# Block-local multi-head attention followed by a routed expert feed-forward network

A Trainium2 kernel in raw Bass, and a series of changes to it. Each change is traced through the code, then its result is given.

The kernel runs 32 token tiles of 128 rows through one software-pipelined loop, `for it in range(FIRST, LAST + 1)`, in which different tiles are at the stages of transpose, query/key product, scores, softmax, projection, norm and dispatch. A second walk, `walk_slots(body3)`, then runs the expert feed-forward over routed slots. Each engine has its own instruction stream inside `nc.Block()`, and streams are ordered only by semaphores such as `wlo_done`, `xl_done`, `st_done` and `w1l_done`. Operands of `product` are kept as a high and a low part, and it adds three terms of them in PSUM. The sync queue loads inputs and builds the stacked buffers `qs` and `ks`, the scalar engine writes high parts and exponentials, and the vector engine writes low parts, maxima and norms.

## The inputs

The reference program's inputs, by name, type and shape:

~~~text
L0_attn_x: float32 [2, 2048, 256]
L0_attn_W_attn: float32 [256, 768]
L0_attn_b_attn: float32 [768]
L0_attn_W_proj: float32 [256, 256]
L0_attn_b_proj: float32 [256]
L0_ffn_Wr: float32 [8, 256]
L0_ffn_W1: float32 [8, 256, 1024]
L0_ffn_b1: float32 [8, 1024]
L0_ffn_Wo: float32 [1024, 256]
L0_ffn_bo: float32 [256]
L0_ffn_gamma: float32 [256]
L0_ffn_beta: float32 [256]
~~~

## The kernel

This version passes the check below. Parts that the changes do not touch are left out, as marked.

~~~python
import concourse.bass as bass
from concourse import mybir
from contextlib import ExitStack
def attention_then_routed_ffn(
    nc: bass.Bass,
    x: bass.AP,
    w_attn: bass.AP,
    b_attn: bass.AP,
    w_proj: bass.AP,
    b_proj: bass.AP,
    w_router: bass.AP,
    w1: bass.AP,
    b1: bass.AP,
    w_out: bass.AP,
    b_out: bass.AP,
    gamma: bass.AP,
    beta: bass.AP,
    out: bass.AP,
):
    f32, f16, bf16 = mybir.dt.float32, mybir.dt.float16, mybir.dt.bfloat16
    i32 = mybir.dt.int32
    ALU = mybir.AluOpType
    ACT = mybir.ActivationFunctionType
    AX = mybir.AxisListType
    P = 128
    B, T, C = x.shape
    E, _, I = w1.shape
    N = B * T
    HEADS = 16
    HD = C // HEADS
    BLK = 64
    SCALE = float(HD) ** -0.5
    TILES = N // P
    SEQ = T // P
    CC = C // P
    PAIRS = HEADS // 2
    STRIPS = PAIRS // CC
    UNITS_T = CC * 2
    STACK = 3 * HD
    MROWS = STACK + BLK
    ALIGNED = 2 * STACK
    LEAD = 4
    VRING = 4
    VW = 3 * HD
    IC = I // P
    HALF = P // 2
    MIXED = E // 2
    SLOT_TILES = TILES + MIXED
    ENTRIES = TILES + 2 * MIXED
    SOURCES = 3 * E
    WHOLE = (N - E * (P - 1)) // P
    REGION = N + P
    SLOTS = E * REGION + E * P
    W_UP = 64.0
    W_DOWN = 1.0 / W_UP
    DEN = 1.0 / 256
    EPS_OUTER, EPS_FFN = 1e-5, 1e-12
    ONE, MASKED = 32768.0, -65504.0
    SHUT = -1e30
    ROW = C + 1
    NO_TOKEN = 1 << 20
    UNITS = E * CC
# ... lines 63 to 66 left out
    slots = nc.dram_tensor("slots", [SLOTS, ROW], f32, kind="Internal").ap()
    qk_s = nc.dram_tensor("qk_s", [2, TILES // 2, P, 3, CC, 2 * P], f16, kind="Internal").ap()
    PARTS = ((0, 0, 1), (0, 1, 0))
    def wait(eng, sem, count):
        if not isinstance(count, int) or count > 0:
            eng.wait_ge(sem, count)
    ctx = ExitStack()
    with ctx:
        def sb(name, shape, dt):
            return ctx.enter_context(nc.sbuf_tensor(name, shape, dt))
        def sem(name):
            return ctx.enter_context(nc.semaphore(name))
# ... lines 79 to 112 left out
        XRING = 9
# ... lines 114 to 183 left out
        def room_table(at, shape):
            a, b = shape
            return room_t[:, at:at + a * b].rearrange("p (a b) -> p a b", b=b)
# ... lines 187 to 211 left out
        ps = ctx.enter_context(nc.psum_tensor("ps", [P, 8, 512], f32))
        def ps_x(t):
            return ps[:, 0 if t >= LEAD else 4 + t % 2, 0:CC * P].rearrange("p (k t) -> p k t", k=CC)
        def ps_qk(t):
            return ps[:, 6 if t < LEAD and t % 2 else 0, :].rearrange("p (w m t) -> p w m t", w=2, m=CC)
# ... lines 217 to 239 left out
        vtop_ld = [sem(f"vtop_ld{k}") for k in range(2)]
        vlow_ld = [sem(f"vlow_ld{k}") for k in range(2)]
        w1_ld = [sem(f"w1_ld{k}") for k in range(2)]
        fill_st, pad_st = sem("fill_st"), sem("pad_st")
        disp_st = [sem(f"disp_st{k}") for k in range(2)]
        consts_done, consts_step, masks_done, zeros_done, less_step = sem("consts_done"), sem("consts_step"), sem("masks_done"), sem("zeros_done"), sem("less_step")
        ident_done, bqk_clear = sem("ident_done"), sem("bqk_clear")
        last_done = sem("last_done")
        window_done = [sem(f"window_done{k}") for k in range(2)]
        whi_done, wlo_done = sem("whi_done"), sem("wlo_done")
        centre_step, turned_out, bias_done, lb_done = sem("centre_step"), sem("turned_out"), sem("bias_done"), sem("lb_done")
        setupT_done, setupT_out = sem("setupT_done"), sem("setupT_out")
        xT_done, xh_done, xl_done = sem("xT_done"), sem("xh_done"), sem("xl_done")
        qk_done, qkh_done, qkl_done = sem("qk_done"), sem("qkh_done"), sem("qkl_done")
        v_done, v_out = sem("v_done"), sem("v_out")
        s_done, mx_done, mxT_done, mxT_out = sem("s_done"), sem("mx_done"), sem("mxT_done"), sem("mxT_out")
        st_done, exp_done, pv_done = sem("st_done"), sem("exp_done"), sem("pv_done")
        rden_done, rdenh_done, rdenp_done, rdenT_done, rdenT_out, att_done = sem("rden_done"), sem("rdenh_done"), sem("rdenp_done"), sem("rdenT_done"), sem("rdenT_out"), sem("att_done")
        ah_done, al_done = sem("ah_done"), sem("al_done")
# ... lines 259 to 279 left out
        QK_LOADS, ATTN_LOADS, SMALL_LOADS, FFN_LOADS = 2, 3, 2, 4
        QK_STORES, ROW_STORES = 6, 3
        N_CONSTS = 1
        def apart(eng):
            eng.wait_ge(attn_w_ld, 16 * ATTN_LOADS)
        def a_tile(t):
            return 0 <= t < TILES
        def upto(t):
            return min(t + 1, TILES)
        FIRST, LAST = -LEAD, TILES + 2
        def unit(step):
            return step % CC, step // CC, 2 * (step % CC) + step // CC
        def stack_loads(g):
            return sum(4 + 2 * (n > 0) for n in range(g % 2, g + 1, 2))
        def turned(it):
            if it < 0:
                return range(min(it + LEAD + (it > FIRST), LEAD), min(it + LEAD + 2, LEAD))
            return range(it + LEAD, min(it + LEAD + 1, TILES))
        WO_AT, WO_PIECES = 8, 4
        def wo_piece(it):
            n = it - WO_AT
            return slice(n * IC // WO_PIECES, (n + 1) * IC // WO_PIECES) if 0 <= n < WO_PIECES else None
        def first_block(t, b):
            return b == 0 and t % SEQ == 0
        def walk_slots(body):
            last = SLOT_TILES - 1
            for j in range(-2, last + 3):
                body(j, j % 2, j + 2 <= last, 0 <= j + 1 <= last, 0 <= j <= last, 0 <= j - 1 <= last, 0 <= j - 2 <= last)
        def entries(t):
            return [t] if t < TILES else [2 * t - TILES, 2 * t - TILES + 1]
        def landed(t):
            return sum(len(entries(n)) for n in range(t % 2, t + 1, 2))
        block = ctx.enter_context(nc.Block())
        @block.sync
        def _(sp):
            sp.dma_start(xin[0], x_rows[0]).then_inc(xin_ld[0], 16)
            w_attn_in = w_attn.rearrange("(k p) n -> p k n", p=P)
            sp.dma_start(wa_in[:, :, 0:2 * C], w_attn_in[:, :, 0:2 * C]).then_inc(qk_w_ld, 16)
            sp.dma_start(bqk_in[:, :], b_attn[0:2 * C].unsqueeze(0)).then_inc(qk_w_ld, 16)
            for k in range(1, 3):
                sp.dma_start(xin[k], x_rows[k]).then_inc(xin_ld[k], 16)
            sp.dma_start(wa_in[:, :, 2 * C:3 * C], w_attn_in[:, :, 2 * C:3 * C]).then_inc(v_w_ld, 16)
            sp.dma_start(bv[:, :], b_attn[2 * C:3 * C].unsqueeze(0).broadcast_to([P, C])).then_inc(attn_w_ld, 16)
            sp.dma_start(wp_in, w_proj.rearrange("(k p) n -> p k n", p=P)).then_inc(attn_w_ld, 16)
            sp.dma_start(bp[:, :], b_proj.unsqueeze(0).broadcast_to([P, C])).then_inc(attn_w_ld, 16)
            def constant_rows(k):
                sp.dma_start(qs[k][1:ALIGNED:2, :, :],
                             ident_w[0:STACK, :].unsqueeze(1).broadcast_to([STACK, HEADS, 2 * P])).then_inc(rows_st[k], 16)
                sp.dma_start(qs[k][ALIGNED:MROWS, :, :],
                             ident_w[STACK:BLK, :].unsqueeze(1).broadcast_to([BLK - STACK, HEADS, 2 * P]))\
                    .then_inc(rows_st[k], 16)
                sp.dma_start(ks[k][1:ALIGNED:2, :, :, :].rearrange("p b h n -> p (b h) n"),
                             mask_w[STACK:ALIGNED, :].unsqueeze(1).broadcast_to([ALIGNED - STACK, 2 * HEADS, 2 * P]))\
                    .then_inc(rows_st[k], 16)
            sp.wait_ge(zeros_done, 1)
            sp.wait_ge(masks_done, 1)
            constant_rows(0)
            def stack_sources(g):
                return (qk_s[w, g].rearrange("(h d) j m n -> (d j) h m n", d=HD) for w in range(2))
            def windows(g, m, new):
                k = g % 2
                dst = ks[k][0:ALIGNED:2, 0, :, :].rearrange("r (h m) n -> r h m n", m=CC)[:, :, m, :]
                sp.dma_start(dst[:, :, BLK:2 * P], new[:, :, m, 0:2 * P - BLK]).then_inc(stack_ld[k], 16)
                if g > 0:
                    prev = qk_s[1, g - 1].rearrange("(h d) j m n -> (d j) h m n", d=HD)
                    sp.dma_start(dst[:, :, 0:BLK], prev[:, :, m, 2 * P - BLK:2 * P]).then_inc(stack_ld[k], 16)
            def stacks_begin(g):
                k = g % 2
                sp.wait_ge(qk_st[k], 16 * QK_STORES * (g // 2 + 1))
                wait(sp, st_done, 4 * (2 * g - 2))
                q, new = stack_sources(g)
                sp.dma_start(qs[k][0:ALIGNED:2, :, :].rearrange("r (h m) n -> r h (m n)", m=CC),
                             q.rearrange("r h m n -> r h (m n)")).then_inc(stack_ld[k], 16)
                windows(g, 0, new)
            def stacks_end(g):
                k = g % 2
                q, new = stack_sources(g)
                windows(g, 1, new)
                sp.dma_start(ks[k][0:ALIGNED:2, 1, :, :].rearrange("r (h m) n -> r h (m n)", m=CC),
                             new.rearrange("r h m n -> r h (m n)")).then_inc(stack_ld[k], 16)
            for it in range(FIRST, LAST + 1):
                m = it
# ... lines 362 to 367 left out
                        wait(sp, pv_done, 4 * (m + 1 - VRING) + 4)
                        sp.dma_start(v_even[(m + 1) % VRING][0:BLK, :, :], v_odd[m % VRING][BLK:P, :, :])\
                            .then_inc(vlow_ld[(m + 1) % 2], 16)
                if it % 2 == 0 and a_tile(it + 2):
                    stacks_begin((it + 2) // 2)
                    if it < 0:
                        stacks_end((it + 2) // 2)
                if it % 2 == 1 and it > 0 and a_tile(it + 1):
                    stacks_end((it + 1) // 2)
                n = it
                if a_tile(n):
                    cols = slice(n % 2 * I // 2, (n % 2 + 1) * I // 2)
                    wait(sp, w1l_done, n - 1)
                    sp.dma_start(w1_in[:, cols], w1_units[n // 2][:, cols]).then_inc(w1_ld[n % 2], 16)
                n = it + LEAD + 2
                if a_tile(n) and n > 2:
                    wait(sp, xT_done, n - 2)
                    wait(sp, y_done, n + 1 - XRING)
                    if 6 <= n < XRING:
                        sp.wait_ge(wlo_done, 2)
                    sp.dma_start(xin[n % XRING], x_rows[n]).then_inc(xin_ld[n % 3], 16)
                if it == FIRST + 2:
                    constant_rows(1)
                if it == 2:
                    sp.dma_start(slots[E * REGION:SLOTS, :].rearrange("(j p) c -> p j c", p=P),
                                 fill[:, :].unsqueeze(1).broadcast_to([P, E, ROW])).then_inc(fill_st, 16)
                if it == 4:
                    sp.dma_start(wo_in, w_out.rearrange("(k p) n -> p k n", p=P)).then_inc(ffn_w_ld, 16)
                    for dst, src in ((bo, b_out), (gam[:, :], gamma), (bet, beta)):
                        sp.dma_start(dst, src.unsqueeze(0).broadcast_to([P, C])).then_inc(ffn_w_ld, 16)
                n = it + LEAD
                if n % 2 == 1 and a_tile(n):
# ... lines 400 to 409 left out
            for k in range(2):
                sp.wait_ge(disp_st[k], 16 * TILES // 2)
            def rows_of(dst, t, first, last, landing):
                n = P // len(entries(t))
                for k, entry in enumerate(entries(t)):
                    at = sp.value_load(base[0:1, entry:entry + 1], min_val=0, max_val=SLOTS - n)
                    sp.dma_start(dst[k * n:(k + 1) * n, :], slots[bass.ds(at, n), first:last]).then_inc(landing, 16)
            rows_of(xa[0], 0, 0, C, xa_ld[0])
            rows_of(xa[1], 1, 0, C, xa_ld[1])
# ... lines 419 to 443 left out
        def _(pool):
            step = [0]
            def link(ins):
                step[0] += 1
                ins.then_inc(consts_step, 1)
                pool.wait_ge(consts_step, step[0])
            nc.gpsimd.memset(ones16[:, :], 1.0)
            link(nc.gpsimd.memset(ident[:, :], 0.0))
            nc.gpsimd.affine_select(out=ident[:, :], in_=ident[:, :], compare_op=ALU.not_equal, fill=1.0,
                                    base=0, pattern=[[-1, P]], channel_multiplier=1).then_inc(ident_done, 1)
            nc.gpsimd.memset(bqk[:, :], 0.0).then_inc(bqk_clear, 1)
            pool.wait_ge(bqk_clear, 1)
            link(nc.gpsimd.memset(mask_w, 0.0))
# ... lines 457 to 468 left out
            for b in range(2):
# ... lines 470 to 472 left out
                link(nc.gpsimd.affine_select(
                    out=last_rows[:, b, :, :, :], in_=last_rows[:, b, :, :, :], compare_op=ALU.not_equal, fill=-ONE,
                    base=ALIGNED - MROWS - STRIPS * b, pattern=[[-1, STRIPS], [-2 * STRIPS, CC], [0, P]],
                    channel_multiplier=1))
            nc.gpsimd.memset(zero[:, :], 0.0).then_inc(last_done, 1)
            pool.wait_ge(last_done, 1)
            link(nc.gpsimd.tensor_copy(ident_b[:, :], ident[:, :]))
            link(nc.gpsimd.memset(shut[:, :], 0.0))
# ... lines 481 to 521 left out
            nc.gpsimd.memset(upto_s[:, 0:1], 0.0)
            def count_up(out, pattern, base=0):
                return nc.gpsimd.iota(out, pattern=pattern, base=base, channel_multiplier=0,
                                      allow_small_or_imprecise_dtypes=True)
            count_up(thresholds[:, :, :], [[0, E], [HALF, 2 * TILES + 1]])
            count_up(run_no[:, :], [[1, TILES]])
            count_up(half_no[:, :], [[1, 2 * MIXED]], TILES)
            count_up(half_up[:, :].rearrange("p (t h) -> p t h", h=2), [[1, MIXED], [1, 2]])
            count_up(second[:, :].rearrange("p (t h) -> p t h", h=2), [[0, MIXED], [HALF, 2]]).then_inc(consts_done, 1)
            pool.wait_ge(attn_w_ld, 16 * ATTN_LOADS)
            for it in range(FIRST, LAST + 1):
                n = it - 3
                if a_tile(n):
                    apart(pool)
                    wait(pool, number_done, n - 1)
                    pool.wait_ge(slot_done, n + 1)
                    pool.wait_ge(x1_done, n + 1)
                    nc.gpsimd.indirect_dma_start(
                        out=slots, out_offset=bass.IndirectOffsetOnAxis(ap=slot_of[n % 2][:, :], axis=0),
# ... lines 541 to 606 left out
            walk_slots(body3)
        @block.scalar
        def _(act):
            act.dma_start(wr_in[:, :], w_router).then_inc(small_ld, 16)
            act.dma_start(b1_in[:, :], b1.rearrange("e (k p) -> (e k) p", p=P)).then_inc(small_ld, 16)
            act.wait_ge(qk_w_ld, 16 * QK_LOADS)
            nc.scalar.activation(wa[0][:, :, 0:2 * C], wa_in[:, :, 0:2 * C], ACT.Copy, scale=W_UP).then_inc(whi_done, 1)
            act.wait_ge(bqk_clear, 1)
            nc.scalar.activation(bqk[0:1, :], bqk_in[:, :], ACT.Copy, scale=W_UP).then_inc(whi_done, 1)
            def window_rows(k, b):
                heads = ks[k][ALIGNED:P, b, :, :].rearrange("r (i e m) (t n) -> r i e m t n", e=2, m=CC, t=2)
                for e in range(2):
                    for t in range(2):
                        last = nc.scalar.activation(heads[:, :, e, :, t, :], last_rows[:, b, :, :, :], ACT.Copy)
                last.then_inc(window_done[k], 1)
            for it in range(FIRST, LAST + 1):
                def exps(step):
                    u = unit(step)[2]
                    if it == step == 0:
                        for k in range(2):
                            act.wait_ge(rows_st[k], 16 * ROW_STORES)
                    act.wait_ge(st_done, 4 * it + step + 1)
                    wait(act, pv_done, 4 * it + step - 3)
                    nc.scalar.activation(probs[:, u, :, :, :], ps_t[step].rearrange("p (i e q) -> p i e q", i=STRIPS, e=2),
                                         ACT.Exp, scale=SCALE).then_inc(exp_done, 1)
                def maxima_rows(b):
                    q = qs[it // 2 % 2][ALIGNED:P, :, it % 2 * P + b * BLK:it % 2 * P + b * BLK + BLK]
                    nc.scalar.activation(q.rearrange("p (i h) n -> p i h n", i=STRIPS),
                                         ps_mx.rearrange("p e m n -> p (e m) n").unsqueeze(1)
                                         .broadcast_to([P - ALIGNED, STRIPS, 2 * CC, BLK]),
                                         ACT.Copy, scale=1.0 / ONE).then_inc(mxT_out, 1)
                new, old = it + LEAD, it - 2
                for t in turned(it):
                    act.wait_ge(xT_done, t + 1)
                    wait(act, v_done, t - 3)
                    nc.scalar.activation(xT[t % 4][0][:, :, :], ps_x(t), ACT.Copy).then_inc(xh_done, 1)
                if it == FIRST + 1:
                    act.wait_ge(v_w_ld, 16)
                    nc.scalar.activation(wa[0][:, :, 2 * C:3 * C], wa_in[:, :, 2 * C:3 * C], ACT.Copy, scale=W_UP)\
                        .then_inc(whi_done, 1)
                if it == FIRST + 2:
                    act.wait_ge(setupT_done, 1)
                    ps_wrT = ps[:, 1, 0:CC * E].rearrange("p (k e) -> p k e", k=CC)
                    nc.scalar.activation(wa[0][:, :, 3 * C:3 * C + E], ps_wrT, ACT.Copy, scale=W_UP)
                    nc.scalar.activation(wrT[:, :, :], ps_wrT, ACT.Copy)
                    nc.scalar.activation(b1T[:, :], ps[:, 1, P:P + E * IC], ACT.Copy).then_inc(setupT_out, 1)
                if it == FIRST + 3:
                    act.wait_ge(setupT_done, 3)
                    nc.scalar.activation(wp[0][:, :, C:C + E], ps_wr, ACT.Copy, scale=W_UP)
                    act.wait_ge(attn_w_ld, 16 * ATTN_LOADS)
                    nc.scalar.activation(wp[0][:, :, 0:C], wp_in, ACT.Copy, scale=W_UP).then_inc(whi_done, 1)
                if wo_piece(it):
                    act.wait_ge(ffn_w_ld, 16 * FFN_LOADS)
                    nc.scalar.activation(wo[0][:, wo_piece(it), :], wo_in[:, wo_piece(it), :], ACT.Copy, scale=W_UP)\
                        .then_inc(whi_done, 1)
                if a_tile(it + 1):
                    m = it + 1
                    act.wait_ge(v_done, m + 1)
                    if m == 0:
                        act.wait_ge(consts_done, N_CONSTS)
                    wait(act, pv_done, 4 * (m - VRING) + 4)
                    wait(act, vtop_ld[m % 2], 16 * ((m - VRING) // 2 + 1))
                    wait(act, vlow_ld[(m + 1) % 2], 16 * ((m - VRING) // 2 + 1))
                    nc.scalar.activation(
                        v_odd[m % VRING][:, :, :].rearrange("p s (e d) -> p s e d", d=HD)[:, :, 0:3:2, :],
                        ps_v[:, 0:C].rearrange("p (s e d) -> p s e d", e=2, d=HD), ACT.Copy).then_inc(v_out, 1)
                cur = a_tile(it)
                if cur:
# ... lines 675 to 680 left out
                if a_tile(n):
                    act.wait_ge(rdenT_done, n + 1)
                    wait(act, att_done, n)
                    nc.scalar.activation(rdenT[:, :, :], ps_rden, ACT.Copy).then_inc(rdenT_out, 1)
                if cur:
                    exps(1)
                if a_tile(new):
                    act.wait_ge(qk_done, new + 1)
                    wait(act, qk_st[new // 2 % 2], 16 * QK_STORES * (new // 4))
                    nc.scalar.activation(qk[new // 2 % 2][0][:, :, :, new % 2 * P:new % 2 * P + P].rearrange("p w m t -> p (w m) t"),
                                         ps_qk(new).rearrange("p w m t -> p (w m) t"), ACT.Copy, scale=W_DOWN)\
                        .then_inc(qkh_done, 1)
                if it == FIRST + 1:
                    act.wait_ge(last_done, 1)
                    window_rows(0, 0)
                if it == FIRST + 2:
                    window_rows(0, 1)
                if it == FIRST + 3:
                    window_rows(1, 0)
                    window_rows(1, 1)
                if a_tile(old):
                    act.wait_ge(y_done, old + 1)
                    act.wait_ge(shift_done, old + 1)
                    wait(act, disp_st[old % 2], 16 * (old // 2))
                    nc.scalar.activation(row[old % 2][:, 0:C], y[:, :], ACT.Identity, bias=shift_by[:, :], scale=rstd[:, :])\
                        .then_inc(x1_done, 1)
                if cur:
                    exps(2)
                    exps(3)
                    piece, cols = it // 2, slice(it % 2 * I // 2, (it % 2 + 1) * I // 2)
                    act.wait_ge(w1_ld[it % 2], 16 * (it // 2 + 1))
                    nc.scalar.activation(w1s[0][:, piece, cols], w1_in[:, cols], ACT.Copy, scale=W_UP)\
                        .then_inc(w1h_done, 1)
            def body3(j, p, load, up, down, norm, emit):
                if load:
                    act.wait_ge(sT_done, j + 3)
                    wait(act, h_done, 2 * j + 2)
                    nc.scalar.activation(sT[p][0][:, :, :], ps_sx[p], ACT.Copy).then_inc(sh_done, 1)
                if up:
                    if j + 1 == TILES:
# ... lines 721 to 724 left out
                    for half in range(2):
# ... lines 726 to 737 left out
                        nc.scalar.activation(h[1 - p][0][:, ics[0]:ics[-1] + 1, :],
                                             g[1 - p][:, ics[0]:ics[-1] + 1, :], ACT.Copy).then_inc(hh_done, 1)
            nc.scalar.activation(table_in[:, :], zero[0:1, :], ACT.Gelu)
            act.wait_ge(slots_known, 1)
            walk_slots(body3)
        @block.vector
        def _(dve):
            dve.wait_ge(ident_done, 1)
            nc.vector.tensor_reduce(less[:, :], ident[:, 1:P:4], AX.X, ALU.add).then_inc(less_step, 1)
            dve.wait_ge(less_step, 1)
            nc.vector.tensor_scalar(less[:, :], less[:, :], -1.0, None, ALU.mult).then_inc(less_step, 1)
            dve.wait_ge(less_step, 2)
            dve.wait_ge(small_ld, 16 * SMALL_LOADS)
            nc.vector.tensor_reduce(wr_mean[:, :], wr_in[:, :], AX.X, ALU.add).then_inc(centre_step, 1)
            dve.wait_ge(centre_step, 1)
            nc.vector.tensor_scalar(wr_mean[:, :], wr_mean[:, :], 1.0 / C, None, ALU.mult).then_inc(centre_step, 1)
            dve.wait_ge(centre_step, 2)
            nc.vector.tensor_scalar(wr_in[:, :], wr_in[:, :], wr_mean[:, :], None, ALU.subtract).then_inc(centre_step, 1)
            nc.vector.memset(ks[0][0:ALIGNED, 0, :, 0:BLK], 0.0).then_inc(zeros_done, 1)
            dve.wait_ge(whi_done, 1)
            for k in range(CC):
                nc.vector.scalar_tensor_tensor(wa[1][:, k, 0:2 * C], wa_in[:, k, 0:2 * C], W_UP, wa[0][:, k, 0:2 * C],
                                               ALU.mult, ALU.subtract)
            dve.wait_ge(whi_done, 2)
            nc.vector.scalar_tensor_tensor(bqk[32:33, :], bqk_in[:, :], W_UP, bqk[0:1, :],
                                           ALU.mult, ALU.subtract).then_inc(wlo_done, 1)
            for it in range(FIRST, LAST + 1):
                def maxima(step):
                    if not a_tile(it):
                        return
                    u = unit(step)[2]
                    dve.wait_ge(s_done, 4 * it + step + 1)
                    wait(dve, mxT_done, it - 1)
                    at = MROWS - ALIGNED + STRIPS * u
                    nc.vector.tensor_reduce(mx[it % 2][:, at:at + STRIPS],
                                            ps_s[step].rearrange("p (i k) -> p i k", k=P), AX.X, ALU.max)\
                        .then_inc(mx_done, 1)
                new, done, old = it + LEAD, it - 1, it - 2
                def router_x(m):
                    dve.wait_ge(v_out, m + 1)
                    wait(dve, lg_done, m - 3)
                    nc.vector.tensor_tensor(lx[:, m % 4, :], ps_v[:, C:C + E], lb[:, :], ALU.add).then_inc(lx_done, 1)
# ... lines 780 to 792 left out
                    apart(dve)
                    dve.wait_ge(bn_done, old + 1)
                    wait(dve, rstd_done, old)
                    nc.vector.bn_aggr(meanvar[:, :], stats[:, :]).then_inc(mv_done, 1)
                for t in turned(it):
                    dve.wait_ge(xh_done, t + 1)
                    wait(dve, v_done, t - 3)
                    nc.vector.tensor_tensor(xT[t % 4][1][:, :, :], ps_x(t), xT[t % 4][0][:, :, :], ALU.subtract)\
                        .then_inc(xl_done, 1)
                maxima(2)
                maxima(3)
                if a_tile(done):
                    dve.wait_ge(pv_done, 4 * done + 4)
                    wait(dve, rdenT_done, done)
                    wait(dve, rdenp_done, done)
                    nc.vector.reciprocal(rden[:, :], ps_den).then_inc(rden_done, 1)
                    dve.wait_ge(rden_done, done + 1)
                    nc.vector.tensor_copy(rden_hi[:, :], rden[:, :]).then_inc(rdenh_done, 1)
                    dve.wait_ge(rdenh_done, done + 1)
# ... lines 812 to 827 left out
                if a_tile(done):
                    piece, cols = done // 2, slice(done % 2 * I // 2, (done % 2 + 1) * I // 2)
                    dve.wait_ge(w1h_done, done + 1)
                    nc.vector.scalar_tensor_tensor(w1s[1][:, piece, cols], w1_in[:, cols], W_UP,
                                                   w1s[0][:, piece, cols], ALU.mult, ALU.subtract)\
                        .then_inc(w1l_done, 1)
                if a_tile(done):
                    dve.wait_ge(rdenT_out, done + 1)
                    wait(dve, al_done, done)
                    nc.vector.tensor_tensor(att[:, :, :], ps_num, rdenT[:, :, :], ALU.mult).then_inc(att_done, 1)
                if a_tile(new):
                    dve.wait_ge(qkh_done, new + 1)
                    wait(dve, qk_st[new // 2 % 2], 16 * QK_STORES * (new // 4))
                    hi, lo = (qk[new // 2 % 2][s][:, :, :, new % 2 * P:new % 2 * P + P].rearrange("p w m t -> p (w m) t")
                              for s in range(2))
# ... lines 843 to 850 left out
                    dve.wait_ge(place_done, old + 1)
                    dve.wait_ge(onehot_done, old + 1)
                    nc.vector.tensor_tensor(placed[:, :], place[old % 2][:, 0, :], onehot[:, :], ALU.mult)\
                        .then_inc(placed_done, 1)
                    apart(dve)
                    dve.wait_ge(placed_done, old + 1)
                    wait(dve, disp_st[old % 2], 16 * (old // 2))
                    nc.vector.tensor_reduce(slot_of[old % 2][:, :], placed[:, :], AX.X, ALU.max).then_inc(slot_done, 1)
                if it == FIRST + 1:
                    dve.wait_ge(whi_done, 3)
                    for k in range(CC):
                        last = nc.vector.scalar_tensor_tensor(wa[1][:, k, 2 * C:3 * C], wa_in[:, k, 2 * C:3 * C], W_UP,
                                                              wa[0][:, k, 2 * C:3 * C], ALU.mult, ALU.subtract)
                    last.then_inc(wlo_done, 1)
                if it == FIRST + 2:
                    dve.wait_ge(setupT_out, 1)
                    nc.vector.scalar_tensor_tensor(wa[1][:, :, 3 * C:3 * C + E],
                                                   ps[:, 1, 0:CC * E].rearrange("p (k e) -> p k e", k=CC), W_UP,
                                                   wa[0][:, :, 3 * C:3 * C + E], ALU.mult, ALU.subtract).then_inc(wlo_done, 1)
                    dve.wait_ge(setupT_done, 2)
                    nc.vector.tensor_copy(wpT, ps_wpT)
                    nc.vector.tensor_copy(bvT, ps_bT[0]).then_inc(turned_out, 1)
                if it == FIRST + 3:
                    dve.wait_ge(setupT_done, 3)
                    nc.vector.tensor_tensor(bp[:, :], ps_bp, bp[:, :], ALU.add).then_inc(bias_done, 1)
                    dve.wait_ge(whi_done, 4)
                    nc.vector.scalar_tensor_tensor(wp[1][:, :, C:C + E], ps_wr, W_UP, wp[0][:, :, C:C + E],
                                                   ALU.mult, ALU.subtract)
                    nc.vector.scalar_tensor_tensor(wp[1][:, :, 0:C], wp_in, W_UP, wp[0][:, :, 0:C],
                                                   ALU.mult, ALU.subtract).then_inc(wlo_done, 1)
                    dve.wait_ge(setupT_done, 4)
                    nc.vector.tensor_copy(bpT, ps_bT[1]).then_inc(turned_out, 1)
                    dve.wait_ge(setupT_done, 5)
                    nc.vector.tensor_scalar(lb[:, :], ps_lb, W_UP, None, ALU.mult).then_inc(lb_done, 1)
                    dve.wait_ge(lb_done, 1)
                    router_x(0)
                if wo_piece(it):
                    dve.wait_ge(whi_done, 5 + it - WO_AT)
                    nc.vector.scalar_tensor_tensor(wo[1][:, wo_piece(it), :], wo_in[:, wo_piece(it), :], W_UP,
                                                   wo[0][:, wo_piece(it), :], ALU.mult, ALU.subtract).then_inc(wlo_done, 1)
            step = [0]
            def link(ins):
                step[0] += 1
                ins.then_inc(table_step, 1)
                dve.wait_ge(table_step, step[0])
# ... lines 896 to 914 left out
            def place_runs(number, passed, skips, a, b):
                n = b - a
                link(nc.vector.tensor_tensor(passed, number.unsqueeze(2).broadcast_to([1, n, SOURCES]),
                                             upto_s[:, 1:SOURCES + 1].unsqueeze(1).broadcast_to([1, n, SOURCES]), ALU.is_ge))
                link(nc.vector.tensor_tensor(skips, passed, skip[:, :].unsqueeze(1).broadcast_to([1, n, SOURCES]), ALU.mult))
                link(nc.vector.tensor_reduce(offset[:, a:b], skips, AX.X, ALU.add))
                link(nc.vector.scalar_tensor_tensor(base_f[:, a:b], number, float(P), offset[:, a:b], ALU.mult, ALU.add))
            def name_experts(passed, a, b):
                link(nc.vector.tensor_reduce(expert_f[:, a:b], passed[:, :, 0:SOURCES - 1], AX.X, ALU.add))
                for n in (E, 2 * E):
                    link(nc.vector.scalar_tensor_tensor(expert_f[:, a:b], passed[:, :, n - 1], -float(E), expert_f[:, a:b],
                                                        ALU.mult, ALU.add))
                nc.vector.tensor_copy(expert[:, a:b], expert_f[:, a:b]).then_inc(slots_known, 1)
# ... lines 928 to 939 left out
            def body3(j, p, load, up, down, norm, emit):
                def split(t, buf, half):
                    a, b = half * IC // 2, (half + 1) * IC // 2
                    dve.wait_ge(hh_done, 2 * t + 1 + half)
                    wait(dve, ffn_done, t - 1)
                    nc.vector.tensor_tensor(h[buf][1][:, a:b, :], g[buf][:, a:b, :], h[buf][0][:, a:b, :],
                                            ALU.subtract).then_inc(hl_done, 1)
                if norm:
                    dve.wait_ge(ffn_done, j)
# ... lines 949 to 994 left out
        def _(pe):
            mm = nc.tensor.matmul
            def product(dst, left, right, start=True, stop=True):
                terms = [(l, r) for k in range(len(left)) for l, r in
                         ((left[k][0], right[k][0]), (left[k][1], right[k][0]), (left[k][0], right[k][1]))]
                for n, (l, r) in enumerate(terms):
                    last = mm(dst, l, r, start=start and n == 0, stop=stop and n == len(terms) - 1)
                return last
            def queries(t, c, i, e, b):
                return qs[t // 2 % 2][:, CC * (2 * i + e) + c, t % 2 * P + b * BLK:t % 2 * P + b * BLK + BLK]
            def keys(t, c, i, e, b):
                return ks[t // 2 % 2][:, b, CC * (2 * i + e) + c, t % 2 * P:t % 2 * P + P]
            pe.wait_ge(ident_done, 1)
            for it in range(FIRST, LAST + 1):
# ... lines 1009 to 1077 left out
                if a_tile(old):
# ... lines 1079 to 1081 left out
                    if old == 0:
                        pe.wait_ge(wlo_done, 4)
                    product(ps_proj, [tuple(attT[s][:, 2 * c:2 * c + 2, :].rearrange("p b q -> p (b q)") for s in range(2))
                                      for c in range(CC)],
# ... lines 1086 to 1100 left out
                if a_tile(it + 1):
                    m = it + 1
                    if m == 0:
                        pe.wait_ge(wlo_done, 3)
                    wait(pe, lg_done, old + 1)
                    product(ps_v, [(xT[m % 4][0][:, k, :], xT[m % 4][1][:, k, :]) for k in range(CC)],
                            [(wa[0][:, k, 2 * C:3 * C + E], wa[1][:, k, 2 * C:3 * C + E]) for k in range(CC)]).then_inc(v_done, 1)
                values(3)
                if a_tile(it):
# ... lines 1110 to 1113 left out
                def queries_keys(ms):
                    if not a_tile(new):
                        return
                    if ms[0] == 0:
                        pe.wait_ge(xl_done, new + 1)
                        if it == FIRST:
                            pe.wait_ge(wlo_done, 1)
                        if new < LEAD:
                            wait(pe, qkh_done, new - 1)
                            wait(pe, qkl_done, new - 1)
                    for m in ms:
                        cols = slice(m * P, (m + 1) * P)
                        dst = ps_qk(new)[:, m // CC, m % CC, :]
                        mm(dst, bqk[:, cols], ones16[:, :], start=True, stop=False)
                        last = product(dst, [(wa[0][:, k, cols], wa[1][:, k, cols]) for k in range(CC)],
                                       [(xT[new % 4][0][:, k, :], xT[new % 4][1][:, k, :]) for k in range(CC)], start=False)
                    if ms[-1] == 2 * CC - 1:
                        last.then_inc(qk_done, 1)
                queries_keys((0, 1, 2))
                if a_tile(done):
                    pe.wait_ge(rdenp_done, done + 1)
                    wait(pe, place_done, old)
                    for u in range(UNITS_T):
                        for i in range(STRIPS):
                            r = slice(32 * i, 32 * i + 32)
# ... lines 1139 to 1181 left out
                if a_tile(old):
                    pe.wait_ge(onehot_done, old + 1)
                    pe.wait_ge(rdenT_out, upto(done))
                    mm(ps_rank[:, 0, :], before[:, :], onehot[:, :], start=True, stop=True)
                    mm(ps_rank[:, 1, :], ones_b[:, :], onehot[:, :], start=True, stop=True).then_inc(rank_done, 1)
            TURNS, AHEAD = 17, 3
            def body3(j, p, load, up, down, norm, emit):
# ... lines 1189 to 1200 left out
                def weights(s, e, k, ic):
                    return w1s[s][:, bass.ds(e * CC + k, 1), ic * P:(ic + 1) * P].rearrange("p a i -> p (a i)")
                if down:
                    wait(pe, y2_done, j - 1)
                def output(first, last):
                    for n in range(first, last):
                        ic, (hs, ws) = n // 3, ((0, 0), (1, 0), (0, 1))[n % 3]
                        if n in (0, 3 * IC // 2):
                            pe.wait_ge(hl_done, 2 * j + 1 + (n > 0))
                        ins = mm(ps_y[p], h[p][hs][:, ic, :], wo[ws][:, ic, :], start=n == 0, stop=n == 3 * IC - 1)
                        if n == 3 * IC - 1:
                            ins.then_inc(ffn_done, 1)
                def turns(g):
                    return max(g - AHEAD, 0) * TURNS // (IC * CC - AHEAD)
# ... lines 1215 to 1238 left out
_INS = ['L0_attn_x', 'L0_attn_W_attn', 'L0_attn_b_attn', 'L0_attn_W_proj', 'L0_attn_b_proj', 'L0_ffn_Wr',
        'L0_ffn_W1', 'L0_ffn_b1', 'L0_ffn_Wo', 'L0_ffn_bo', 'L0_ffn_gamma', 'L0_ffn_beta']
_OUTS = [((2, 2048, 256), 'float32')]
def kernel(**inputs):
# ... lines 1243 to 1248 left out
    for name in _INS:
        a = _np.ascontiguousarray(inputs[name])
        arrays[f"in_{name}_dram"] = a
        args.append(nc.dram_tensor(f"in_{name}_dram", a.shape, _mybir.dt.from_np(a.dtype), kind="ExternalInput").ap())
    for i, (shape, dtype) in enumerate(_OUTS):
        dt = _mybir.dt.from_np(_np.dtype(dtype))
        args.append(nc.dram_tensor(f"out_{i}_dram", shape, dt, kind="ExternalOutput").ap())
# ... lines 1256 to 1260 left out
~~~

## The check

Each version is built for the chip and then run in the instruction-level simulator with its race detector on. The run must end, and the outputs must be finite and agree with the reference within bounds. A version can fail by a data race (a PSUM bank conflict among them), a semaphore race, a deadlock, NaN or inf, wrong values, a read of memory that it has not written, or a refusal by the build. The simulator fills memory that was never written with NaN and refuses most reads of bytes that still belong to an earlier tile.

## Change 1, to the kernel above

This one passes the check and is taken as given; a later change starts from it.

~~~diff
--- before.py
+++ after.py
@@ -756,11 +756,9 @@
             nc.vector.memset(ks[0][0:ALIGNED, 0, :, 0:BLK], 0.0).then_inc(zeros_done, 1)
             dve.wait_ge(whi_done, 1)
             for k in range(CC):
-                nc.vector.scalar_tensor_tensor(wa[1][:, k, 0:2 * C], wa_in[:, k, 0:2 * C], W_UP, wa[0][:, k, 0:2 * C],
-                                               ALU.mult, ALU.subtract)
-            dve.wait_ge(whi_done, 2)
-            nc.vector.scalar_tensor_tensor(bqk[32:33, :], bqk_in[:, :], W_UP, bqk[0:1, :],
-                                           ALU.mult, ALU.subtract).then_inc(wlo_done, 1)
+                last = nc.vector.scalar_tensor_tensor(wa[1][:, k, 0:2 * C], wa_in[:, k, 0:2 * C], W_UP, wa[0][:, k, 0:2 * C],
+                                                      ALU.mult, ALU.subtract)
+            last.then_inc(wlo_done, 1)
             for it in range(FIRST, LAST + 1):
                 def maxima(step):
                     if not a_tile(it):
~~~

## Change 2, to the kernel above

~~~diff
--- before.py
+++ after.py
@@ -299,6 +299,8 @@
         def wo_piece(it):
             n = it - WO_AT
             return slice(n * IC // WO_PIECES, (n + 1) * IC // WO_PIECES) if 0 <= n < WO_PIECES else None
+        def window_rows(k, b, e, t):
+            return ks[k][ALIGNED:P, b, :, :].rearrange("r (i e m) (t n) -> r i e m t n", e=2, m=CC, t=2)[:, :, e, :, t, :]
         def first_block(t, b):
             return b == 0 and t % SEQ == 0
         def walk_slots(body):
@@ -374,11 +376,6 @@
                         stacks_end((it + 2) // 2)
                 if it % 2 == 1 and it > 0 and a_tile(it + 1):
                     stacks_end((it + 1) // 2)
-                n = it
-                if a_tile(n):
-                    cols = slice(n % 2 * I // 2, (n % 2 + 1) * I // 2)
-                    wait(sp, w1l_done, n - 1)
-                    sp.dma_start(w1_in[:, cols], w1_units[n // 2][:, cols]).then_inc(w1_ld[n % 2], 16)
                 n = it + LEAD + 2
                 if a_tile(n) and n > 2:
                     wait(sp, xT_done, n - 2)
@@ -386,6 +383,11 @@
                     if 6 <= n < XRING:
                         sp.wait_ge(wlo_done, 2)
                     sp.dma_start(xin[n % XRING], x_rows[n]).then_inc(xin_ld[n % 3], 16)
+                n = it + 1
+                if a_tile(n):
+                    cols = slice(n % 2 * I // 2, (n % 2 + 1) * I // 2)
+                    wait(sp, w1l_done, n - 1)
+                    sp.dma_start(w1_in[:, cols], w1_units[n // 2][:, cols]).then_inc(w1_ld[n % 2], 16)
                 if it == FIRST + 2:
                     constant_rows(1)
                 if it == 2:
~~~

The change adds an outer `window_rows` helper and issues each `w1_in` load one iteration earlier, after the `xin` load. Two things are to be checked: whether the sync queue, waiting on `w1l_done` at its new place, has already issued every transfer needed to reach that count, and whether the bytes of `w1_in` being loaded are free of earlier readers and writers at that point.

With `n = it + 1`, the load in iteration `it` waits for `w1l_done` at `it`; loads 0 and 1 wait for nothing. The vector engine makes that count in its own iteration `it`, where `done` is `it - 1`, after `w1h_done` reaches `it`. The scalar copy behind it needs load `it - 1`, issued in sync iteration `it - 2`. Ahead of it, `maxima(3)` needs tile `it`'s stacks, which `stacks_begin` and `stacks_end` issue by iteration `it - 1`, and the `xT` subtraction needs tile `it + 4`, whose `xin` load was issued in iteration `it - 2`. `reciprocal` needs `pv_done` for tile `it - 1`, and the printed `v_even` copy for that tile was issued in iteration `it - 2`. All of these stand ahead of the wait.

Load `n` overwrites half `n % 2` of `w1_in`, last filled by load `n - 2`. No printed line touches `w1_in` ahead of loads 0 and 1; its declaration is left out. The subtraction for tile `n - 2` makes `w1l_done` `n - 1`, and it waited for `w1h_done` at `n - 1`, so both readers of the half are finished. Each `w1_ld[n % 2]` has one load in flight, as the scalar engine's count expects. The scalar engine's local two-argument `window_rows` hides the new helper.

Verdict: it passes the check.

Result: the version passed the check.

## Change 3, on top of change 1

~~~diff
--- before.py
+++ after.py
@@ -246,7 +246,7 @@
         ident_done, bqk_clear = sem("ident_done"), sem("bqk_clear")
         last_done = sem("last_done")
         window_done = [sem(f"window_done{k}") for k in range(2)]
-        whi_done, wlo_done = sem("whi_done"), sem("wlo_done")
+        whi_done, wlo_done, bqkl_done = sem("whi_done"), sem("wlo_done"), sem("bqkl_done")
         centre_step, turned_out, bias_done, lb_done = sem("centre_step"), sem("turned_out"), sem("bias_done"), sem("lb_done")
         setupT_done, setupT_out = sem("setupT_done"), sem("setupT_out")
         xT_done, xh_done, xl_done = sem("xT_done"), sem("xh_done"), sem("xl_done")
@@ -299,6 +299,8 @@
         def wo_piece(it):
             n = it - WO_AT
             return slice(n * IC // WO_PIECES, (n + 1) * IC // WO_PIECES) if 0 <= n < WO_PIECES else None
+        def window_rows(k, b, e, t):
+            return ks[k][ALIGNED:P, b, :, :].rearrange("r (i e m) (t n) -> r i e m t n", e=2, m=CC, t=2)[:, :, e, :, t, :]
         def first_block(t, b):
             return b == 0 and t % SEQ == 0
         def walk_slots(body):
@@ -797,6 +799,10 @@
                     wait(dve, v_done, t - 3)
                     nc.vector.tensor_tensor(xT[t % 4][1][:, :, :], ps_x(t), xT[t % 4][0][:, :, :], ALU.subtract)\
                         .then_inc(xl_done, 1)
+                if it == FIRST:
+                    dve.wait_ge(whi_done, 2)
+                    nc.vector.scalar_tensor_tensor(bqk[32:33, :], bqk_in[:, :], W_UP, bqk[0:1, :],
+                                                   ALU.mult, ALU.subtract).then_inc(bqkl_done, 1)
                 maxima(2)
                 maxima(3)
                 if a_tile(done):
@@ -855,6 +861,10 @@
                     wait(dve, disp_st[old % 2], 16 * (old // 2))
                     nc.vector.tensor_reduce(slot_of[old % 2][:, :], placed[:, :], AX.X, ALU.max).then_inc(slot_done, 1)
                 if it == FIRST + 1:
+                    dve.wait_ge(last_done, 1)
+                    for e, t in ((0, 0), (0, 1), (1, 0), (1, 1)):
+                        last = nc.vector.tensor_copy(window_rows(0, 1, e, t), last_rows[:, 1, :, :, :])
+                    last.then_inc(window_done[0], 1)
                     dve.wait_ge(whi_done, 3)
                     for k in range(CC):
                         last = nc.vector.scalar_tensor_tensor(wa[1][:, k, 2 * C:3 * C], wa_in[:, k, 2 * C:3 * C], W_UP,
~~~

The change adds an outer `window_rows` helper, a vector write of `bqk[32:33, :]` that increments `bqkl_done`, and vector copies into the second-block window rows of `ks[0]` that increment `window_done[0]`. Two things are to be checked: whether the matmuls reading `bqk` are ordered against the row 32 write, and whether the scalar and vector writes of those `ks[0]` rows are ordered with each other.

At `it == FIRST`, `turned(it)` is `range(0, 2)`. The vector engine issues the `xT` subtractions for tiles 0 and 1, raising `xl_done` to 1 and 2, and only then writes `bqk[32:33, :]`, which increments `bqkl_done`. In the version it starts from, `wlo_done` reaches 1 at the last `wa[1]` split, before the loop. `queries_keys` with `new` at 0 waits for `xl_done` 1 and `wlo_done` 1, then issues `mm(dst, bqk[:, cols], ones16[:, :], start=True, stop=False)`, which reads row 32 too. Both counts are met ahead of the row 32 write, and no line of the diff that creates `bqkl_done` waits on it. The read and the write are unordered.

The scalar engine still runs its local `window_rows(0, 1)` at `FIRST + 2`, and the vector engine copies the same rows at `FIRST + 1`, with no wait on `window_done[0]` in either place. That second fault is met later: the vector copy stands behind `qkh_done` 2, so behind tile 1's products, while the `bqk` read belongs to tile 0.

Verdict: it fails with a data race.

Result: the version failed with a data race.

~~~text
RaceCondition: Single-core race (core 0)
READ(bqk) without proper synchronization with prior op WRITE(bqk) which is DVE instruction #11, but this READ is only synchronized with DVE instructions through #9.
Prior Instruction I-8440 : DVE TensorScalarPtr wait:S[whi_done]>=2 out=[dt.float16@bqk_set+16384:[[512, 1], [1, 512]]] in=[dt.float32@bqk_in_set:[[512, 1], [1, 512]], 64, dt.float16@bqk_set:[[512, 1], [1, 512]]] op0=AluOpType.mult reverse0=False op1=AluOpType.subtract reverse1=False apply_transpose=False is_tensor_scalar_addr=False is_scalar_tensor_tensor=True is_tensor_tensor_scan=False negate_second_output=False  update:S[bqkl_done]++1
[cut]
~~~

## Change 4, to the kernel above

~~~diff
--- before.py
+++ after.py
@@ -625,6 +625,7 @@
                     if it == step == 0:
                         for k in range(2):
                             act.wait_ge(rows_st[k], 16 * ROW_STORES)
+                            act.wait_ge(window_done[k], 2)
                     act.wait_ge(st_done, 4 * it + step + 1)
                     wait(act, pv_done, 4 * it + step - 3)
                     nc.scalar.activation(probs[:, u, :, :, :], ps_t[step].rearrange("p (i e q) -> p i e q", i=STRIPS, e=2),
~~~

The change makes the scalar engine wait, in the first call of `exps`, until each `window_done[k]` reaches 2. Two things are to be checked: whether both increments of each `window_done[k]` come from instructions that can complete before this wait is reached, and whether the added wait leaves every engine able to reach the `st_done` count that `exps` waits for next.

`if it == step == 0` puts the new wait in iteration 0 only. `window_done[k]` is incremented by the last of the four copies in `window_rows(k, b)`. The scalar engine calls it with (0, 0) at `FIRST + 1`, (0, 1) at `FIRST + 2`, and (1, 0) and (1, 1) at `FIRST + 3`. `FIRST` is -4, so these are iterations -3, -2 and -1, and two increments for each `k` stand ahead of the wait on the same queue. The copies wait for `last_done`, which gpsimd raises at its set-up memset of `zero`, ahead of its loop. The Trainium skill's PSUM page calls ScalarE's queue strict FIFO, so the copies run without anything behind the wait, and both counts reach 2.

The next line is `act.wait_ge(st_done, 4 * it + step + 1)`, a count of 1. No scalar instruction but a wait lies between the added waits and this one, so all scalar work that the count of 1 needs is issued ahead of them. The added wait is met by earlier scalar work alone and closes no circle with another engine.

Verdict: it passes the check.

Result: the version passed the check.
